# A change to a kernel

A Trainium2 kernel in raw Bass. Each change is traced through the code before it is run; then its result is given, and at the end why.

## The inputs

From the reference program:

~~~python
kernel_name = 'mk_adaln_attn_ffn_d1_seqx_r4_6756a5'
~~~

The reference program's inputs, by name, type and shape:

~~~text
x: float32 [64, 64, 512]
itok_B_0_7: int32 [64]
fside_8xS_0: float32 [8, 64]
itok_B_1_198: int32 [64]
L0_cond_weights: float32 [8, 64, 64]
L0_attn_Wq: float32 [512, 512]
L0_attn_Wk: float32 [512, 512]
L0_attn_Wv: float32 [512, 512]
L0_attn_Wo: float32 [512, 512]
L0_cond2_weights: float32 [200, 64, 64]
L0_ffn_w_up: float32 [1024, 512]
L0_ffn_w_down: float32 [512, 1024]
~~~

## The kernel

This version passes the check below.

~~~python
from contextlib import ExitStack
import concourse.bass as bass
from concourse import mybir
ALU = mybir.AluOpType
ACT = mybir.ActivationFunctionType
AX = mybir.AxisListType
F32 = mybir.dt.float32
F32R = mybir.dt.float32r
BF16 = mybir.dt.bfloat16
I32 = mybir.dt.int32
RADD = bass.bass_isa.ReduceOp.add
P = 128
B, T, D = 64, 64, 512
H, DH = 16, 32
FF = 1024
NPAIR = B // 2
KC = D // P
FC = FF // P
HC = P // DH
GT = 2 * P
UNROLL = 4
MAGIC = 12582912.0
QB = 127.0
EPS = 1e-5
N_CST = H * T + P + P + HC
HALF = 2048
def adaln_attn_ffn(nc, x, idx1, bias_table, idx2, w1, wqT, wkT, wvT, woT, w2, upT, downT, cst, out):
    ctx = ExitStack()
    with ctx:
        def sb(name, shape, dt=F32):
            return ctx.enter_context(nc.sbuf_tensor(name, shape, dt))
        def sem(name):
            return ctx.enter_context(nc.semaphore(name))
        names = ["wk", "wq", "wv", "wo"]
        w_hi = {n: sb(f"{n}_hi", [P, KC, D], F32R) for n in names}
        w_lo = {n: sb(f"{n}_lo", [P, KC, D], F32R) for n in names}
        up_w = sb("up_w", [P, KC, FF], BF16)
        down_w = sb("down_w", [P, FC, D], BF16)
        cst_sb = sb("cst_sb", [P, N_CST])
        alibi = cst_sb[:, 0:H * T].rearrange("p (h k) -> p h k", h=H)
        had = cst_sb[:, H * T:H * T + P]
        ident = cst_sb[:, H * T + P:H * T + 2 * P]
        head_mask = cst_sb[:, H * T + 2 * P:]
        ident_bf = sb("ident_bf", [P, P], BF16)
        idx_sb = sb("idx_sb", [1, 2 * B], I32)
        x_in = sb("x_in", [P, 2, D])
        w1_bd = sb("w1_bd", [P, 2, P])
        bias_in = sb("bias_in", [P, 2, P])
        x_res = sb("x_res", [P, 2, D])
        w2_bd = sb("w2_bd", [P, 2, P])
        h_sum = sb("h_sum", [P, 2, KC, P])
        h_hi = sb("h_hi", [P, 2, KC, GT], F32R)
        h_lo = sb("h_lo", [P, 2, KC, GT], F32R)
        kT = sb("kT", [P, 2, KC, GT])
        qT = sb("qT", [P, 2, KC, GT])
        v = sb("v", [P, UNROLL, D])
        k_bd = sb("k_bd", [P, KC, HC, P])
        s = sb("s", [P, H, T])
        srow = sb("srow", [P, 3, H])
        p_bd = sb("p_bd", [P, H, P])
        pT = sb("pT", [P, 2, HC, P])
        oT_hi = sb("oT_hi", [P, KC, P], F32R)
        oT_lo = sb("oT_lo", [P, KC, P], F32R)
        x1 = sb("x1", [P, 2, D])
        gT = sb("gT", [P, KC, P])
        gT2 = sb("gT2", [P, KC, P])
        y1 = sb("y1", [P, D])
        q1 = sb("q1", [P, D], BF16)
        q1T = sb("q1T", [P, KC, P], BF16)
        hid = sb("hid", [P, 2, FC, P])
        late = sb("late", [P, HALF])
        y2 = late[:, 0:FF]
        q2 = sb("q2", [P, FF], BF16)
        q2T = sb("q2T", [P, FC, P], BF16)
        out_sb = late[:, FF:HALF].rearrange("p (s n) -> p s n", s=2)
        sc1 = sb("sc1", [P, 6])
        sc2 = sb("sc2", [P, 8])
        wsum = sb("wsum", [P, 2, 6])
        banks = [ctx.enter_context(nc.psum_tensor(f"bank{i}", [P, 512], F32)) for i in range(2, 8)]
        ps01 = ctx.enter_context(nc.psum_tensor("bank01", [P, 1024], F32))
        bank = [ps01[:, 0:512], ps01[:, 512:1024]] + [b[:, :] for b in banks]
        s_idx1 = sem("s_idx1")
        s_idx2 = sem("s_idx2")
        s_cst = sem("s_cst")
        s_bd_zero = sem("s_bd_zero")
        s_pbd_zero = sem("s_pbd_zero")
        s_identb = sem("s_identb")
        s_wraw = {n: sem(f"s_{n}_raw") for n in names}
        s_wkhi = sem("s_wkhi")
        s_whi = sem("s_whi")
        s_wlo = sem("s_wlo")
        s_fraw = [sem(f"s_fraw{i}") for i in range(2)]
        a_fsum = sem("a_fsum")
        s_fsum = sem("s_fsum")
        s_ftotal = sem("s_ftotal")
        a_fround = sem("a_fround")
        s_fclip = sem("s_fclip")
        s_fready = sem("s_fready")
        s_cin1 = [sem(f"s_cin1_{i}") for i in range(2)]
        s_cin2 = [sem(f"s_cin2_{i}") for i in range(2)]
        s_stored = [sem(f"s_stored_{i}") for i in range(2)]
        s_h = sem("s_h")
        s_qk = sem("s_qk")
        s_v = sem("s_v")
        s_s = sem("s_s")
        s_pt = sem("s_pt")
        s_pv = sem("s_pv")
        s_wo = sem("s_wo")
        s_g = sem("s_g")
        s_f1 = sem("s_f1")
        s_q1t = sem("s_q1t")
        s_up = sem("s_up")
        s_f2 = sem("s_f2")
        s_q2t = sem("s_q2t")
        s_down = sem("s_down")
        a_hhi = sem("a_hhi")
        a_qk = sem("a_qk")
        a_v = sem("a_v")
        a_exp = sem("a_exp")
        a_pt = sem("a_pt")
        a_kbd = sem("a_kbd")
        a_ohi = sem("a_ohi")
        a_g = sem("a_g")
        a_y1 = sem("a_y1")
        a_relu = sem("a_relu")
        a_sq = sem("a_sq")
        a_y2 = sem("a_y2")
        d_h = sem("d_h")
        d_soft = sem("d_soft")
        d_pn = sem("d_pn")
        d_pt = sem("d_pt")
        d_olo = sem("d_olo")
        d_x1 = sem("d_x1")
        d_q1 = sem("d_q1")
        d_q1c = sem("d_q1c")
        d_q1t = sem("d_q1t")
        d_sq = sem("d_sq")
        d_had = sem("d_had")
        d_q2 = sem("d_q2")
        d_q2c = sem("d_q2c")
        d_q2t = sem("d_q2t")
        d_out = sem("d_out")
        p_hlo = sem("p_hlo")
        p_pn = sem("p_pn")
        p_had = sem("p_had")
        p_g = sem("p_g")
        def peeled_loop(eng, step, last=UNROLL):
            for c in range(UNROLL):
                step(c, c)
            with eng.Fori(1, (NPAIR - last) // UNROLL) as i:
                for c in range(UNROLL):
                    step(i * UNROLL + c, UNROLL + c)
            for c in range(NPAIR - last, NPAIR + 2):
                step(c, c)
        def work(c):
            return c < NPAIR, 1 <= c <= NPAIR, c >= 2, c + 2 < NPAIR, c + 4 < NPAIR
        def ring(c, n):
            return bank[2 + (7 * c + n) % 2]
        def h_bank(c):
            return bank[max(7 - c, 4) if c < UNROLL else 7]
        def pt_bank(k):
            return bank[(4, 7, 4, 5)[k]]
        def ffn_stage(n, half):
            return (hid[:].rearrange("p a b c -> p (a b c)"), late[:, :])[half]
        def ffn_half(n, half):
            return (up_w, down_w)[n][:].rearrange("p a b -> p (a b)")[:, half * HALF:(half + 1) * HALF]
        JOBS = [("wk", m) for m in range(KC)] + [("wq", m) for m in range(KC)]
        block = ctx.enter_context(nc.Block())
        def load_x(eng, p, sl):
            eng.dma_start(x_in[:, sl, :], x[bass.ds(p * P, P), :]).then_inc(s_cin1[sl], 16)
        def load_w1_bias(eng, p, sl):
            for e in range(2):
                b = eng.value_load(idx_sb[0:1, bass.ds(p * 2 + e, 1)], min_val=0, max_val=w1.shape[0] - 1)
                r = slice(e * T, e * T + T)
                eng.dma_start(w1_bd[r, sl, r], w1[bass.ds(b, 1)].rearrange("a c d -> (a c) d")).then_inc(s_cin1[sl], 16)
                eng.dma_start(bias_in[:, sl, r], bias_table[bass.ds(b, 1), :].broadcast_to([P, T])).then_inc(s_cin1[sl], 16)
        @block.sync
        def _(sp):
            sp.dma_start(idx_sb[0:1, 0:B], idx1.rearrange("(a n) -> a n", a=1)).then_inc(s_idx1, 16)
            sp.dma_start(idx_sb[0:1, B:2 * B], idx2.rearrange("(a n) -> a n", a=1)).then_inc(s_idx2, 16)
            def load_cond1(p, c):
                load_x(sp, p, c % 2)
                load_w1_bias(sp, p, c % 2)
            def load_cond2(p, c):
                sl = c % 2
                sp.dma_start(x_res[:, sl, :], x[bass.ds(p * P, P), :]).then_inc(s_cin2[sl], 16)
                for e in range(2):
                    b = sp.value_load(idx_sb[0:1, bass.ds(p * 2 + (e + B), 1)], min_val=0, max_val=w2.shape[0] - 1)
                    r = slice(e * T, e * T + T)
                    sp.dma_start(w2_bd[r, sl, r], w2[bass.ds(b, 1)].rearrange("a c d -> (a c) d")).then_inc(s_cin2[sl], 16)
            def load_ffn_weight(n):
                for half in range(2):
                    stage = ffn_stage(n, half)
                    src = (upT, downT)[n].rearrange("(k p) n -> p k n", p=P)
                    k = src.shape[1] // 2
                    sp.dma_start(stage.rearrange("p (k n) -> p k n", k=k), src[:, half * k:(half + 1) * k, :]).then_inc(s_fraw[n], 16)
            load_x(sp, 0, 0)
            load_x(sp, 1, 1)
            sp.wait_ge(s_idx1, 16)
            sp.wait_ge(s_bd_zero, 1)
            load_w1_bias(sp, 0, 0)
            sp.wait_ge(s_wraw["wq"], 16)
            load_ffn_weight(0)
            for n in range(2, 4):
                sp.wait_ge(d_h, n - 1)
                load_cond1(n, n)
            sp.wait_ge(s_idx2, 16)
            sp.wait_ge(s_bd_zero, 2)
            for n in range(2):
                load_cond2(n, n)
            for n in range(4, 6):
                sp.wait_ge(d_h, n - 1)
                load_cond1(n, n)
            sp.wait_ge(s_fclip, 2)
            load_ffn_weight(1)
            def step(p, c):
                attn, ffn, fin, nxt, cnd = work(c)
                if fin:
                    sl = c % 2
                    sp.wait_ge(d_out, p - 1)
                    sp.dma_start(out[bass.ds((p - 2) * P, P), :], out_sb[:, sl, :]).then_inc(s_stored[sl], 16)
                if nxt:
                    sp.wait_ge(s_g, p + 1)
                    load_cond2(p + 2, c + 2)
                if c + 6 < NPAIR:
                    sp.wait_ge(d_h, p + 5)
                    load_cond1(p + 6, c + 6)
            peeled_loop(sp, step, last=2 * UNROLL)
            sp.wait_ge(s_stored[0], 16 * (NPAIR // 2))
            sp.wait_ge(s_stored[1], 16 * (NPAIR // 2))
        @block.tensor
        def _(pe):
            def cond1(c):
                for m in range(KC):
                    mm = pe.matmul(h_bank(c)[:, m * P:(m + 1) * P], x_in[:, c % 2, m * P:(m + 1) * P],
                                   w1_bd[:, c % 2, :], start=True, stop=True)
                mm.then_inc(s_h, 1)
            def split_product(dst, lhs, rhs):
                parts = [(0, 0), (0, 1), (1, 0)]
                for k in range(KC):
                    for n, (a, b) in enumerate(parts):
                        mm = pe.matmul(dst, lhs(a, k), rhs(b, k), start=(k == 0 and n == 0),
                                       stop=(k == KC - 1 and n == 2))
                return mm
            def qk_job(c_group, job, dst):
                name, m = JOBS[job]
                w, h = (w_hi[name], w_lo[name]), (h_hi, h_lo)
                split_product(dst[:, 0:GT], lambda a, k: w[a][:, k, m * P:(m + 1) * P],
                              lambda b, k: h[b][:, c_group % 2, k, :]).then_inc(s_qk, 1)
            def v_job(c, dst):
                w, h = (w_hi["wv"], w_lo["wv"]), (h_hi, h_lo)
                t = slice((c % 2) * P, (c % 2) * P + P)
                split_product(dst, lambda a, k: h[a][:, (c // 2) % 2, k, t],
                              lambda b, k: w[b][:, k, :]).then_inc(s_v, 1)
            def first_cond1(c):
                pe.wait_ge(s_cin1[c % 2], 80 * (c // 2 + 1))
                cond1(c)
            first_cond1(0)
            first_cond1(1)
            pe.wait_ge(p_hlo, 2)
            for job in range(8):
                if job % KC == 0:
                    pe.wait_ge(s_wlo, job // KC + 1)
                if job >= 2:
                    pe.wait_ge(a_qk, job - 1)
                qk_job(0, job, bank[2 + job % 2])
                if job == 3:
                    first_cond1(2)
                if job == 5:
                    first_cond1(3)
            pe.wait_ge(s_wlo, 3)
            for c in range(2):
                pe.wait_ge(a_qk, 7 + c)
                v_job(c, bank[2 + c])
            def step(p, c):
                attn, ffn, fin, nxt, cnd = work(c)
                grp = c // 2
                if attn:
                    pe.wait_ge(a_kbd, p + 1)
                    if 1 <= c <= NPAIR - 2:
                        pe.wait_ge(a_qk, p * 4 + 8)
                    if c >= 2:
                        pe.wait_ge(a_y2, p - 1)
                    for m in range(KC):
                        for e in range(2):
                            t0 = (c % 2) * P + e * T
                            dst = ps01[e * T:e * T + T, m * HC * T:(m + 1) * HC * T].rearrange("q (h k) -> q h k", h=HC)
                            mm = pe.matmul(dst, qT[:, grp % 2, m, t0:t0 + T], k_bd[:, m, :, e * T:e * T + T],
                                           start=True, stop=True)
                        if m % 2 == 1:
                            mm.then_inc(s_s, 1)
                if fin:
                    pe.wait_ge(d_q2t, p - 1)
                    if c == 2:
                        pe.wait_ge(s_fready, 4)
                    for k in range(FC):
                        mm = pe.matmul(ring(c, 0), q2T[:, k, :], down_w[:, k, :], start=(k == 0), stop=(k == FC - 1))
                    mm.then_inc(s_down, 1)
                if ffn:
                    pe.wait_ge(p_g, p * 4)
                    for m in range(KC):
                        mm = pe.matmul(bank[5][:, m * P:(m + 1) * P], gT[:, m, :], had, start=True, stop=True)
                    mm.then_inc(s_f1, 1)
                if nxt:
                    if c == 0:
                        pe.wait_ge(a_v, 2)
                    if c % 2 == 0:
                        pe.wait_ge(p_hlo, p + 4)
                    qk_job(grp + 1, (c % 2) * 4, ring(c, 1))
                    if c >= 2:
                        pe.wait_ge(d_out, p - 1)
                    v_job(c + 2, ring(c, 2))
                if ffn:
                    pe.wait_ge(d_q1c, p)
                    if c == 1:
                        pe.wait_ge(s_identb, 1)
                    q1_ps = bank[6].bitcast(BF16)
                    for m in range(KC):
                        mm = pe.transpose(q1_ps[:, m * P:(m + 1) * P], q1[:, m * P:(m + 1) * P], ident_bf[:, :])
                    mm.then_inc(s_q1t, 1)
                if nxt:
                    pe.wait_ge(a_qk, p * 4 + 9)
                    qk_job(grp + 1, (c % 2) * 4 + 1, ring(c, 3))
                if ffn:
                    pe.wait_ge(d_q1t, p)
                    if c == 1:
                        pe.wait_ge(s_fready, 2)
                    for m in range(FC):
                        dst = bank[4 + m // 4][:, (m % 4) * P:(m % 4 + 1) * P]
                        for k in range(KC):
                            mm = pe.matmul(dst, up_w[:, k, m * P:(m + 1) * P], q1T[:, k, :],
                                           start=(k == 0), stop=(k == KC - 1))
                        if m % 4 == 3:
                            mm.then_inc(s_up, 1)
                def p_transpose(k):
                    if k % 2 == 0:
                        pe.wait_ge(d_pn, p * 2 + k // 2 + 1)
                        pe.wait_ge(p_pn, p * 2 + k // 2 + 1)
                    if k == 0 and ffn:
                        pe.wait_ge(a_relu, p * 2 - 1)
                    if k == 1:
                        pe.wait_ge(d_h, min(c, NPAIR - UNROLL) - c + p + UNROLL)
                    if k == 3 and ffn:
                        pe.wait_ge(a_relu, p * 2)
                    for n in range(HC):
                        mm = pe.transpose(pt_bank(k)[:, n * P:(n + 1) * P], p_bd[:, HC * k + n, :], ident)
                    mm.then_inc(s_pt, 1)
                def pv(k):
                    if k == 0:
                        pe.wait_ge(d_pt, p + 1)
                    else:
                        pe.wait_ge(a_pt, p * 3 + k)
                    for n in range(HC):
                        mm = pe.matmul(bank[6][n * DH:(n + 1) * DH, k * P:(k + 1) * P],
                                       v[:, c % UNROLL, (HC * k + n) * DH:(HC * k + n + 1) * DH],
                                       pT[:, k % 2, n, :], start=True, stop=True)
                    return mm
                if attn:
                    p_transpose(0)
                    p_transpose(1)
                if nxt:
                    pe.wait_ge(a_v, p + 3)
                    qk_job(grp + 1, (c % 2) * 4 + 2, ring(c, 4))
                if attn:
                    pv(0)
                    pv(1)
                    p_transpose(2)
                    p_transpose(3)
                if cnd:
                    pe.wait_ge(s_cin1[c % 2], (p - c % 2) * 40 + 240)
                    cond1(c + 4)
                if attn:
                    pv(2)
                    pv(3).then_inc(s_pv, 1)
                if ffn:
                    pe.wait_ge(d_had, p * 6)
                    for m in range(FC):
                        mm = pe.matmul(ps01[:, m * P:(m + 1) * P], hid[:, 1, m, :], had, start=True, stop=True)
                    mm.then_inc(s_f2, 1)
                if attn:
                    pe.wait_ge(a_ohi, p + 1)
                    pe.wait_ge(d_olo, p + 1)
                    if nxt:
                        pe.wait_ge(a_qk, p * 4 + 10)
                    if c == 0:
                        pe.wait_ge(s_wlo, 4)
                    w, o = (w_hi["wo"], w_lo["wo"]), (oT_hi, oT_lo)
                    split_product(ring(c, 5), lambda a, k: o[a][:, k, :], lambda b, k: w[b][:, k, :]).then_inc(s_wo, 1)
                if nxt:
                    pe.wait_ge(a_qk, p * 4 + 11)
                    qk_job(grp + 1, (c % 2) * 4 + 3, ring(c, 6))
                if attn:
                    pe.wait_ge(d_x1, p + 1)
                    for m in range(KC):
                        mm = pe.matmul(bank[4][:, m * P:(m + 1) * P], x1[:, c % 2, m * P:(m + 1) * P],
                                       w2_bd[:, c % 2, :], start=True, stop=True)
                    mm.then_inc(s_g, 1)
                if ffn:
                    pe.wait_ge(d_q2c, p)
                    q2_ps = bank[6].bitcast(BF16)
                    for m in range(FC):
                        mm = pe.transpose(q2_ps[:, m * P:(m + 1) * P], q2[:, m * P:(m + 1) * P], ident_bf[:, :])
                    mm.then_inc(s_q2t, 1)
            peeled_loop(pe, step)
        @block.scalar
        def _(act):
            stages = {"wk": k_bd, "wq": p_bd, "wv": v, "wo": qT}
            def flat(t):
                return t[:].rearrange("p a b c -> p (a b c)" if len(t.shape) == 4 else "p a b -> p (a b)")
            def load_w(name, src):
                act.dma_start(flat(stages[name]).rearrange("p (k n) -> p k n", k=KC),
                              src.rearrange("(k p) n -> p k n", p=P)).then_inc(s_wraw[name], 16)
            def split_w(name):
                act.wait_ge(s_wraw[name], 16)
                act.activation(flat(w_hi[name]), flat(stages[name]), ACT.Copy).then_inc(s_whi, 1)
            def copy_hi(p, c):
                act.wait_ge(d_h, p + 1)
                act.activation(h_hi[:, (c // 2) % 2, :, (c % 2) * P:(c % 2) * P + P], h_sum[:, c % 2],
                               ACT.Copy).then_inc(a_hhi, 1)
            def copy_qk(count, c_group, job, src):
                act.wait_ge(s_qk, count)
                name, m = JOBS[job]
                act.activation((kT if name == "wk" else qT)[:, c_group % 2, m, :], src[:, 0:GT], ACT.Copy).then_inc(a_qk, 1)
            def copy_v(p, c, src):
                act.wait_ge(s_v, p + 1)
                act.activation(v[:, c % UNROLL, :], src, ACT.Copy).then_inc(a_v, 1)
            def spread_k(c, heads):
                t = slice((c % 2) * P, (c % 2) * P + P)
                for h in heads:
                    ins = act.activation(k_bd[:, :, h, :], kT[:, (c // 2) % 2, :, t], ACT.Copy, scale=head_mask[:, h:h + 1])
                if heads[-1] == HC - 1:
                    ins.then_inc(a_kbd, 1)
            def w_abs_sum(n, half):
                act.wait_ge(s_fraw[n], 32)
                act.activation(ffn_half(n, half), ffn_stage(n, half), ACT.Abs, accum_out=wsum[:, n, half:half + 1]).then_inc(a_fsum, 1)
            def w_round(n, half):
                act.wait_ge(s_fsum, 3 * n + 3)
                st = ffn_stage(n, half)
                act.activation(st, st, ACT.Copy, bias=MAGIC, scale=wsum[:, n, 4:5]).then_inc(a_fround, 1)
            load_w("wk", wkT)
            act.wait_ge(s_idx1, 16)
            act.wait_ge(s_bd_zero, 1)
            load_w1_bias(act, 1, 1)
            act.wait_ge(s_wraw["wk"], 16)
            for name, src in (("wq", wqT), ("wv", wvT), ("wo", woT)):
                load_w(name, src)
            act.dma_start(cst_sb[:, :], cst).then_inc(s_cst, 16)
            for c in range(2):
                copy_hi(c, c)
            split_w("wq")
            split_w("wv")
            copy_qk(1, 0, 0, bank[2])
            split_w("wo")
            for job in range(1, 4):
                copy_qk(job + 1, 0, job, bank[2 + job % 2])
            act.wait_ge(s_cst, 16)
            act.wait_ge(s_wlo, 1)
            act.wait_ge(a_qk, 4)
            spread_k(0, range(HC))
            act.wait_ge(s_wlo, 4)
            for job in range(4, 8):
                copy_qk(job + 1, 0, job, bank[2 + job % 2])
                if job in (4, 5):
                    w_abs_sum(0, job - 4)
                if job in (5, 6):
                    copy_hi(job - 3, job - 3)
            act.wait_ge(s_wlo, 3)
            copy_v(0, 0, bank[2])
            w_round(0, 0)
            copy_v(1, 1, bank[3])
            w_round(0, 1)
            def step(p, c):
                attn, ffn, fin, nxt, cnd = work(c)
                grp = c // 2
                spread = attn and c + 1 < NPAIR
                if spread:
                    act.wait_ge(s_s, p * 2 + 2)
                    if c % 2 == 1:
                        act.wait_ge(a_qk, p * 4 + 8)
                    spread_k(c + 1, range(1))
                if c == 1:
                    w_round(1, 0)
                if attn:
                    act.wait_ge(d_soft, p * 14 + 3)
                    act.activation(s[:, 0:8, :], s[:, 0:8, :], ACT.Exp).then_inc(a_exp, 1)
                if c == 1:
                    w_round(1, 1)
                if spread:
                    spread_k(c + 1, range(1, 2))
                if attn:
                    act.wait_ge(d_soft, p * 14 + 6)
                    act.activation(s[:, 8:16, :], s[:, 8:16, :], ACT.Exp).then_inc(a_exp, 1)
                if nxt:
                    copy_qk(p * 4 + 9, grp + 1, (c % 2) * 4, ring(c, 1))
                if ffn:
                    act.wait_ge(d_q1, p * 5 - 1)
                    act.activation(y1[:, :], bank[5], ACT.Copy, bias=MAGIC, scale=sc1[:, 3:4]).then_inc(a_y1, 1)
                if spread:
                    spread_k(c + 1, range(2, HC))
                if nxt:
                    copy_v(p + 2, c + 2, ring(c, 2))
                    copy_qk(p * 4 + 10, grp + 1, (c % 2) * 4 + 1, ring(c, 3))
                if c == 1:
                    act.wait_ge(s_fclip, 4)
                if ffn:
                    for n in range(2):
                        hf = hid[:, 0, 4 * n:4 * n + 4, :].rearrange("p a b -> p (a b)")
                        act.wait_ge(s_up, p * 2 + (n - 1))
                        act.activation(hf, bank[4 + n], ACT.Relu).then_inc(a_relu, 1)
                    act.wait_ge(a_relu, p * 2)
                    act.activation(hf, hf, ACT.Square).then_inc(a_sq, 1)
                def copy_pt(k):
                    act.wait_ge(s_pt, p * 4 + k + 1)
                    act.activation(pT[:, k % 2].rearrange("p a b -> p (a b)"), pt_bank(k), ACT.Copy).then_inc(a_pt, 1)
                if attn:
                    copy_pt(1)
                if nxt:
                    copy_qk(p * 4 + 11, grp + 1, (c % 2) * 4 + 2, ring(c, 4))
                if attn:
                    copy_pt(2)
                    copy_pt(3)
                    act.wait_ge(s_pv, p + 1)
                    act.activation(oT_hi[:].rearrange("p a b -> p (a b)"), bank[6], ACT.Copy).then_inc(a_ohi, 1)
                if c == 0:
                    w_abs_sum(1, 0)
                    w_abs_sum(1, 1)
                if cnd:
                    copy_hi(p + 4, c + 4)
                if ffn:
                    act.wait_ge(d_q2, p * 7 - 1)
                    act.activation(y2, ps01[:, :], ACT.Copy, bias=MAGIC, scale=sc2[:, 4:5]).then_inc(a_y2, 1)
                if nxt:
                    copy_qk(p * 4 + 12, grp + 1, (c % 2) * 4 + 3, ring(c, 6))
                if attn:
                    act.wait_ge(s_g, p + 1)
                    act.activation(gT[:].rearrange("p a b -> p (a b)"), bank[4], ACT.Copy).then_inc(a_g, 1)
            peeled_loop(act, step)
        @block.vector
        def _(dve):
            dve.memset(w1_bd[:], 0.0).then_inc(s_bd_zero, 1)
            dve.memset(w2_bd[:], 0.0).then_inc(s_bd_zero, 1)
            stages = {"wk": k_bd, "wq": p_bd, "wv": v, "wo": qT}
            def flat(t):
                return t[:].rearrange("p a b c -> p (a b c)" if len(t.shape) == 4 else "p a b -> p (a b)")
            def split_w(n):
                name = names[n]
                if n > 0:
                    dve.wait_ge(s_whi, n)
                dve.tensor_tensor(flat(w_lo[name]), flat(stages[name]), flat(w_hi[name]).bitcast(F32),
                                  ALU.subtract).then_inc(s_wlo, 1)
            def add_bias(p, c):
                dve.wait_ge(s_h, p + 1)
                b = bias_in[:, c % 2, :].unsqueeze(1).broadcast_to([P, KC, P])
                dve.tensor_tensor(h_sum[:, c % 2], h_bank(c).rearrange("p (k t) -> p k t", k=KC), b, ALU.add).then_inc(d_h, 1)
            def w_scale(n):
                dve.wait_ge(a_fsum, 2 * n + 2)
                dve.tensor_tensor(wsum[:, n, 5:6], wsum[:, n, 0:1], wsum[:, n, 1:2], ALU.add).then_inc(s_fsum, 1)
                dve.wait_ge(s_ftotal, n + 1)
                dve.tensor_scalar(wsum[:, n, 3:4], wsum[:, n, 2:3], 1.0 / (D * FF), EPS, ALU.mult, ALU.max).then_inc(s_fsum, 1)
                dve.wait_ge(s_fsum, 3 * n + 2)
                dve.reciprocal(wsum[:, n, 4:5], wsum[:, n, 3:4]).then_inc(s_fsum, 1)
            def ternary(n):
                for half in range(2):
                    dve.wait_ge(a_fround, 2 * n + half + 1)
                    dve.tensor_scalar(ffn_half(n, half), ffn_stage(n, half), MAGIC, -1.0, ALU.subtract, ALU.max).then_inc(s_fclip, 1)
                for half in range(2):
                    w = ffn_half(n, half)
                    dve.wait_ge(s_fclip, 2 * n + half + 1)
                    dve.tensor_scalar(w, w, 1.0, None, ALU.min).then_inc(s_fready, 1)
            dve.wait_ge(s_wraw["wk"], 16)
            dve.tensor_copy(flat(w_hi["wk"]), flat(stages["wk"])).then_inc(s_wkhi, 1)
            dve.wait_ge(s_wkhi, 1)
            split_w(0)
            add_bias(0, 0)
            add_bias(1, 1)
            split_w(1)
            split_w(2)
            split_w(3)
            for c in range(2, 4):
                dve.wait_ge(p_hlo, c - 1)
                add_bias(c, c)
            dve.wait_ge(s_cst, 16)
            dve.tensor_copy(ident_bf[:, :], ident).then_inc(s_identb, 1)
            w_scale(0)
            def step(p, c):
                attn, ffn, fin, nxt, cnd = work(c)
                def softmax(half, part):
                    hs = slice(8 * half, 8 * half + 8)
                    c0 = p * 14 + 3 * half
                    if part == 0:
                        dve.wait_ge(s_s, p * 2 + half + 1)
                        dve.scalar_tensor_tensor(s[:, hs, :].rearrange("p h k -> p (h k)"), bank[half], DH ** -0.5,
                                                 alibi[:, hs, :].rearrange("p h k -> p (h k)"), ALU.mult, ALU.add).then_inc(d_soft, 1)
                    elif part == 1:
                        dve.wait_ge(d_soft, c0 + 1)
                        dve.tensor_reduce(srow[:, 0, hs], s[:, hs, :], AX.X, ALU.max).then_inc(d_soft, 1)
                    else:
                        dve.wait_ge(d_soft, c0 + 2)
                        dve.tensor_tensor(s[:, hs, :], s[:, hs, :], srow[:, 0, hs].unsqueeze(2).broadcast_to([P, 8, T]),
                                          ALU.subtract).then_inc(d_soft, 1)
                def exp_sum(half):
                    hs = slice(8 * half, 8 * half + 8)
                    dve.wait_ge(a_exp, p * 2 + half + 1)
                    dve.tensor_reduce(srow[:, 1, hs], s[:, hs, :], AX.X, ALU.add).then_inc(d_soft, 2)
                def normalize(half):
                    hs = slice(8 * half, 8 * half + 8)
                    c0 = p * 14 + 6 + 4 * half
                    dve.wait_ge(d_soft, c0 + 2)
                    dve.reciprocal(srow[:, 2, hs], srow[:, 1, hs]).then_inc(d_soft, 2)
                    dve.wait_ge(d_soft, c0 + 4)
                    dve.tensor_tensor(p_bd[0:T, hs, 0:T], s[0:T, hs, :], srow[0:T, 2, hs].unsqueeze(2).broadcast_to([T, 8, T]),
                                      ALU.mult).then_inc(d_pn, 1)
                def butterfly(st, chunks):
                    w = 1 << st
                    sv = hid[:, st % 2, chunks].rearrange("p (a two w) t -> p a two w t", two=2, w=w)
                    dv = hid[:, (st + 1) % 2, chunks].rearrange("p (a two w) t -> p a two w t", two=2, w=w)
                    for n, op in enumerate((ALU.add, ALU.subtract)):
                        dve.tensor_tensor(dv[:, :, n], sv[:, :, 0], sv[:, :, 1], op).then_inc(d_had, 1)
                if fin:
                    dve.wait_ge(s_q2t, p - 1)
                    dve.tensor_scalar(q2T[:].rearrange("p a b -> p (a b)"), bank[6].bitcast(BF16), -QB, None,
                                      ALU.max).then_inc(d_q2t, 1)
                if attn:
                    for half in range(2):
                        for part in range(3):
                            softmax(half, part)
                if c < 2:
                    ternary(c)
                if fin:
                    sl = c % 2
                    dve.wait_ge(s_down, p - 1)
                    if c >= 4:
                        dve.wait_ge(s_stored[sl], (p - 2 - sl) * 8)
                    dve.scalar_tensor_tensor(out_sb[:, sl, :], ring(c, 0), sc2[:, 5:6], x1[:, sl, :],
                                             ALU.mult, ALU.add).then_inc(d_out, 1)
                if ffn:
                    dve.wait_ge(s_f1, p)
                    dve.tensor_reduce(sc1[:, 0:1], bank[5], AX.X, ALU.max, apply_absolute_value=True).then_inc(d_q1, 1)
                    dve.wait_ge(d_q1, p * 5 - 4)
                    dve.tensor_scalar(sc1[:, 1:2], sc1[:, 0:1], D ** -0.5, EPS, ALU.mult, ALU.max).then_inc(d_q1, 1)
                    dve.wait_ge(d_q1, p * 5 - 3)
                    dve.reciprocal(sc1[:, 2:3], sc1[:, 1:2]).then_inc(d_q1, 1)
                    dve.wait_ge(d_q1, p * 5 - 2)
                    dve.tensor_scalar(sc1[:, 3:4], sc1[:, 2:3], QB, D ** -0.5, ALU.mult, ALU.mult).then_inc(d_q1, 1)
                    dve.tensor_scalar(sc1[:, 4:5], sc1[:, 1:2], wsum[:, 0, 3:4], 1.0 / QB, ALU.mult, ALU.mult).then_inc(d_q1, 1)
                if attn:
                    exp_sum(0)
                if ffn:
                    dve.wait_ge(a_y1, p)
                    dve.tensor_scalar(q1[:, :], y1[:, :], MAGIC, QB, ALU.subtract, ALU.min).then_inc(d_q1c, 1)
                if attn:
                    if c == 0:
                        dve.wait_ge(s_pbd_zero, 1)
                    normalize(0)
                    exp_sum(1)
                if ffn:
                    dve.wait_ge(s_q1t, p)
                    dve.tensor_scalar(q1T[:].rearrange("p a b -> p (a b)"), bank[6].bitcast(BF16)[:, 0:D], -QB, None,
                                      ALU.max).then_inc(d_q1t, 1)
                if attn:
                    normalize(1)
                if ffn:
                    hf = hid[:, 0, 0:4, :].rearrange("p a b -> p (a b)")
                    dve.wait_ge(a_relu, p * 2 - 1)
                    dve.tensor_tensor(hf, hf, hf, ALU.mult).then_inc(d_sq, 1)
                if attn:
                    dve.wait_ge(s_pt, p * 4 + 1)
                    dve.tensor_copy(pT[:, 0].rearrange("p a b -> p (a b)"), pt_bank(0)).then_inc(d_pt, 1)
                if ffn:
                    dve.wait_ge(a_sq, p)
                    butterfly(0, slice(4, 8))
                    dve.wait_ge(d_had, p * 6 - 4)
                    butterfly(1, slice(4, 8))
                    dve.wait_ge(d_had, p * 6 - 2)
                    dve.wait_ge(p_had, p * 4)
                    butterfly(2, slice(0, 8))
                if cnd:
                    dve.wait_ge(p_hlo, p + 3)
                    add_bias(p + 4, c + 4)
                if attn:
                    dve.wait_ge(a_ohi, p + 1)
                    dve.tensor_tensor(oT_lo[:].rearrange("p a b -> p (a b)"), bank[6],
                                      oT_hi[:].rearrange("p a b -> p (a b)").bitcast(F32), ALU.subtract).then_inc(d_olo, 1)
                if ffn:
                    dve.wait_ge(s_f2, p)
                    dve.tensor_reduce(sc2[:, 0:1], ps01[:, :], AX.X, ALU.max, apply_absolute_value=True).then_inc(d_q2, 1)
                    dve.wait_ge(d_q1, p * 5)
                    dve.tensor_scalar(sc2[:, 1:2], sc1[:, 4:5], sc1[:, 4:5], FF ** -0.5, ALU.mult, ALU.mult).then_inc(d_q2, 1)
                    dve.wait_ge(d_q2, p * 7 - 5)
                    dve.tensor_scalar(sc2[:, 2:3], sc2[:, 0:1], sc2[:, 1:2], EPS, ALU.mult, ALU.max).then_inc(d_q2, 1)
                    dve.wait_ge(d_q2, p * 7 - 4)
                    dve.reciprocal(sc2[:, 3:4], sc2[:, 2:3]).then_inc(d_q2, 1)
                    dve.wait_ge(d_q2, p * 7 - 3)
                    dve.tensor_scalar(sc2[:, 4:5], sc2[:, 3:4], sc2[:, 1:2], QB, ALU.mult, ALU.mult).then_inc(d_q2, 2)
                    dve.tensor_scalar(sc2[:, 5:6], sc2[:, 2:3], wsum[:, 1, 3:4], 1.0 / QB, ALU.mult, ALU.mult).then_inc(d_q2, 1)
                if attn:
                    dve.wait_ge(s_wo, p + 1)
                    dve.wait_ge(s_cin2[c % 2], (p - c % 2) * 24 + 48)
                    dve.tensor_tensor(x1[:, c % 2, :], ring(c, 5), x_res[:, c % 2, :], ALU.add).then_inc(d_x1, 1)
                if ffn:
                    dve.wait_ge(a_y2, p)
                    dve.tensor_scalar(q2[:, :], y2, MAGIC, QB, ALU.subtract, ALU.min).then_inc(d_q2c, 1)
                if c == 0:
                    w_scale(1)
            peeled_loop(dve, step)
        @block.gpsimd
        def _(pool):
            def split_lo(p, c):
                pool.wait_ge(a_hhi, p + 1)
                dst = (slice(None), (c // 2) % 2, slice(None), slice((c % 2) * P, (c % 2) * P + P))
                pool.tensor_tensor(h_lo[dst], h_sum[:, c % 2], h_hi[dst].bitcast(F32), ALU.subtract).then_inc(p_hlo, 1)
            def butterflies(src, dst, st, done):
                w = 1 << st
                sv = src.rearrange("p (a two w) t -> p a two w t", two=2, w=w)
                dv = dst.rearrange("p (a two w) t -> p a two w t", two=2, w=w)
                for n, op in enumerate((ALU.add, ALU.subtract)):
                    pool.tensor_tensor(dv[:, :, n], sv[:, :, 0], sv[:, :, 1], op).then_inc(done, 1)
            split_lo(0, 0)
            split_lo(1, 1)
            pool.wait_ge(s_wlo, 2)
            pool.memset(p_bd[:], 0.0).then_inc(s_pbd_zero, 1)
            split_lo(2, 2)
            split_lo(3, 3)
            pool.wait_ge(s_fsum, 1)
            pool.partition_all_reduce(wsum[:, 0, 2:3], wsum[:, 0, 5:6], P, RADD).then_inc(s_ftotal, 1)
            pool.wait_ge(s_ftotal, 1)
            def step(p, c):
                attn, ffn, fin, nxt, cnd = work(c)
                if attn:
                    if c == 0:
                        pool.wait_ge(s_pbd_zero, 1)
                    else:
                        pool.wait_ge(p_g, p * 4)
                    for half in range(2):
                        hs = slice(8 * half, 8 * half + 8)
                        pool.wait_ge(d_soft, p * 14 + 10 + 4 * half)
                        pool.tensor_tensor(p_bd[T:P, hs, T:P], s[T:P, hs, :], srow[T:P, 2, hs].unsqueeze(2).broadcast_to([T, 8, T]),
                                           ALU.mult).then_inc(p_pn, 1)
                    pool.wait_ge(p_pn, p * 2 + 2)
                if c == 0:
                    pool.wait_ge(s_fsum, 4)
                    pool.partition_all_reduce(wsum[:, 1, 2:3], wsum[:, 1, 5:6], P, RADD).then_inc(s_ftotal, 1)
                    pool.wait_ge(s_ftotal, 2)
                if ffn:
                    pool.wait_ge(d_sq, p)
                    butterflies(hid[:, 0, 0:4], hid[:, 1, 0:4], 0, p_had)
                    pool.wait_ge(p_had, p * 4 - 2)
                    butterflies(hid[:, 1, 0:4], hid[:, 0, 0:4], 1, p_had)
                if cnd:
                    split_lo(p + 4, c + 4)
                if attn:
                    pool.wait_ge(a_g, p + 1)
                    butterflies(gT[:], gT2[:], 0, p_g)
                    pool.wait_ge(p_g, p * 4 + 2)
                    butterflies(gT2[:], gT[:], 1, p_g)
            peeled_loop(pool, step)
_ORDER = ["x", "itok_B_0_7", "fside_8xS_0", "itok_B_1_198", "L0_cond_weights", "L0_attn_Wq", "L0_attn_Wk",
          "L0_attn_Wv", "L0_attn_Wo", "L0_cond2_weights", "L0_ffn_w_up", "L0_ffn_w_down"]
_TRANSPOSED = {"L0_attn_Wq", "L0_attn_Wk", "L0_attn_Wv", "L0_attn_Wo", "L0_ffn_w_up", "L0_ffn_w_down"}
def _constants():
    import numpy as np
    slopes = 0.5 ** (np.arange(1, H + 1, dtype=np.float32) * np.float32(8.0 / H))
    q, k = np.arange(P)[:, None] % T, np.arange(T)[None, :]
    bias = np.where(k <= q, 1.0, 0.0)[:, None, :] * slopes[None, :, None] * (k - q)[:, None, :]
    bias = np.where((k <= q)[:, None, :], bias, -1e30).reshape(P, H * T)
    had = np.ones((1, 1))
    while had.shape[0] < P:
        had = np.block([[had, had], [had, -had]])
    mask = (np.arange(P)[:, None] // DH == np.arange(HC)[None, :])
    return np.concatenate([bias, had, np.eye(P), mask], axis=1).astype(np.float32)
def kernel(**inputs):
    import numpy as _np
    import concourse.bacc as _bacc
    from concourse import mybir as _mybir
    from concourse.bass_utils import run_bass_kernel_spmd as _run
    nc = _bacc.Bacc("TRN2", target_bir_lowering=False, num_devices=1)
    arrays, args = {}, []
    def give(name, a):
        arrays[name] = a
        args.append(nc.dram_tensor(name, a.shape, _mybir.dt.from_np(a.dtype), kind="ExternalInput").ap())
    for name in _ORDER:
        a = _np.asarray(inputs[name])
        if name == "x":
            a = a.reshape(B * T, D)
        if name in _TRANSPOSED:
            a = a.T
        give(f"in_{name}_dram", _np.ascontiguousarray(a))
    give("constants_dram", _constants())
    o = nc.dram_tensor("out_0_dram", (B * T, D), F32, kind="ExternalOutput").ap()
    adaln_attn_ffn(nc, *args, o)
    r = _run(nc, [arrays], core_ids=[0])
    return r.results[0]["out_0_dram"].reshape(B, T, D)
~~~

## The check

Each version is built for the chip and then run in the instruction-level simulator with its race detector on. The run must end, and the outputs must be finite and agree with the reference within bounds. A version can fail by a data race, a semaphore race, a deadlock, NaN or inf, wrong values, a read of memory that it has not written, or a refusal by the build. The simulator fills memory that was never written with NaN and refuses most reads of bytes that still belong to an earlier tile. The race detector takes semaphore waits and drains, with what follows from them, as order. Queue order serves between TensorE's matmuls and transposes, except in the row-tile case below; on another engine it does not order a compute instruction's write after an earlier compute instruction's read, whatever the distance. It also counts as data races, when nothing orders them, two engines on one PSUM bank and 32-partition quadrant, reads included; two matmuls from different row tiles of one tiling mode into one bank and quadrant; and two Pool instructions in which different Q7 cores both read or both write the same 16 partitions, the cores being counted from each operand's start partition. A wait on an engine's compute instruction covers its earlier compute instructions. Most reads of SBUF or PSUM bytes last written under another tensor's name are refused, padding included.

## Change 1, to the kernel above

~~~diff
--- before.py
+++ after.py
@@ -199,11 +199,11 @@
             sp.wait_ge(s_idx1, 16)
             sp.wait_ge(s_bd_zero, 1)
             load_w1_bias(sp, 0, 0)
-            sp.wait_ge(s_wraw["wq"], 16)
-            load_ffn_weight(0)
             for n in range(2, 4):
                 sp.wait_ge(d_h, n - 1)
                 load_cond1(n, n)
+                if n == 2:
+                    load_ffn_weight(0)
             sp.wait_ge(s_idx2, 16)
             sp.wait_ge(s_bd_zero, 2)
             for n in range(2):
@@ -264,20 +264,16 @@
                 if job >= 2:
                     pe.wait_ge(a_qk, job - 1)
                 qk_job(0, job, bank[2 + job % 2])
-                if job == 3:
+                if job == 4:
                     first_cond1(2)
-                if job == 5:
+                if job == 6:
                     first_cond1(3)
-            pe.wait_ge(s_wlo, 3)
-            for c in range(2):
-                pe.wait_ge(a_qk, 7 + c)
-                v_job(c, bank[2 + c])
             def step(p, c):
                 attn, ffn, fin, nxt, cnd = work(c)
                 grp = c // 2
                 if attn:
                     pe.wait_ge(a_kbd, p + 1)
-                    if 1 <= c <= NPAIR - 2:
+                    if c <= NPAIR - 2:
                         pe.wait_ge(a_qk, p * 4 + 8)
                     if c >= 2:
                         pe.wait_ge(a_y2, p - 1)
@@ -289,6 +285,10 @@
                                            start=True, stop=True)
                         if m % 2 == 1:
                             mm.then_inc(s_s, 1)
+                if c == 0:
+                    pe.wait_ge(s_wlo, 3)
+                    v_job(0, ring(0, 1))
+                    v_job(1, ring(0, 2))
                 if fin:
                     pe.wait_ge(d_q2t, p - 1)
                     if c == 2:
@@ -303,10 +303,12 @@
                     mm.then_inc(s_f1, 1)
                 if nxt:
                     if c == 0:
-                        pe.wait_ge(a_v, 2)
+                        pe.wait_ge(a_v, 1)
                     if c % 2 == 0:
                         pe.wait_ge(p_hlo, p + 4)
                     qk_job(grp + 1, (c % 2) * 4, ring(c, 1))
+                    if c == 0:
+                        pe.wait_ge(a_v, 2)
                     if c >= 2:
                         pe.wait_ge(d_out, p - 1)
                     v_job(c + 2, ring(c, 2))
@@ -377,18 +379,20 @@
                     for m in range(FC):
                         mm = pe.matmul(ps01[:, m * P:(m + 1) * P], hid[:, 1, m, :], had, start=True, stop=True)
                     mm.then_inc(s_f2, 1)
+                def last_qk():
+                    pe.wait_ge(a_qk, p * 4 + 11)
+                    qk_job(grp + 1, (c % 2) * 4 + 3, ring(c, 6))
+                if c == 0:
+                    last_qk()
                 if attn:
                     pe.wait_ge(a_ohi, p + 1)
                     pe.wait_ge(d_olo, p + 1)
                     if nxt:
                         pe.wait_ge(a_qk, p * 4 + 10)
-                    if c == 0:
-                        pe.wait_ge(s_wlo, 4)
                     w, o = (w_hi["wo"], w_lo["wo"]), (oT_hi, oT_lo)
                     split_product(ring(c, 5), lambda a, k: o[a][:, k, :], lambda b, k: w[b][:, k, :]).then_inc(s_wo, 1)
-                if nxt:
-                    pe.wait_ge(a_qk, p * 4 + 11)
-                    qk_job(grp + 1, (c % 2) * 4 + 3, ring(c, 6))
+                if nxt and c > 0:
+                    last_qk()
                 if attn:
                     pe.wait_ge(d_x1, p + 1)
                     for m in range(KC):
@@ -464,11 +468,6 @@
                     w_abs_sum(0, job - 4)
                 if job in (5, 6):
                     copy_hi(job - 3, job - 3)
-            act.wait_ge(s_wlo, 3)
-            copy_v(0, 0, bank[2])
-            w_round(0, 0)
-            copy_v(1, 1, bank[3])
-            w_round(0, 1)
             def step(p, c):
                 attn, ffn, fin, nxt, cnd = work(c)
                 grp = c // 2
@@ -478,18 +477,22 @@
                     if c % 2 == 1:
                         act.wait_ge(a_qk, p * 4 + 8)
                     spread_k(c + 1, range(1))
-                if c == 1:
-                    w_round(1, 0)
+                if c == 0:
+                    w_round(0, 0)
                 if attn:
                     act.wait_ge(d_soft, p * 14 + 3)
                     act.activation(s[:, 0:8, :], s[:, 0:8, :], ACT.Exp).then_inc(a_exp, 1)
-                if c == 1:
-                    w_round(1, 1)
+                if c == 0:
+                    act.wait_ge(s_wlo, 3)
+                    copy_v(0, 0, ring(0, 1))
                 if spread:
                     spread_k(c + 1, range(1, 2))
                 if attn:
                     act.wait_ge(d_soft, p * 14 + 6)
                     act.activation(s[:, 8:16, :], s[:, 8:16, :], ACT.Exp).then_inc(a_exp, 1)
+                if c == 0:
+                    copy_v(1, 1, ring(0, 2))
+                    w_round(0, 1)
                 if nxt:
                     copy_qk(p * 4 + 9, grp + 1, (c % 2) * 4, ring(c, 1))
                 if ffn:
@@ -529,11 +532,15 @@
                 if ffn:
                     act.wait_ge(d_q2, p * 7 - 1)
                     act.activation(y2, ps01[:, :], ACT.Copy, bias=MAGIC, scale=sc2[:, 4:5]).then_inc(a_y2, 1)
+                if c == 0:
+                    w_round(1, 0)
                 if nxt:
                     copy_qk(p * 4 + 12, grp + 1, (c % 2) * 4 + 3, ring(c, 6))
                 if attn:
                     act.wait_ge(s_g, p + 1)
                     act.activation(gT[:].rearrange("p a b -> p (a b)"), bank[4], ACT.Copy).then_inc(a_g, 1)
+                if c == 0:
+                    w_round(1, 1)
             peeled_loop(act, step)
         @block.vector
         def _(dve):
@@ -621,11 +628,9 @@
                     dve.tensor_scalar(q2T[:].rearrange("p a b -> p (a b)"), bank[6].bitcast(BF16), -QB, None,
                                       ALU.max).then_inc(d_q2t, 1)
                 if attn:
-                    for half in range(2):
-                        for part in range(3):
-                            softmax(half, part)
-                if c < 2:
-                    ternary(c)
+                    for part in range(3):
+                        softmax(0, part)
+                    softmax(1, 0)
                 if fin:
                     sl = c % 2
                     dve.wait_ge(s_down, p - 1)
@@ -633,6 +638,9 @@
                         dve.wait_ge(s_stored[sl], (p - 2 - sl) * 8)
                     dve.scalar_tensor_tensor(out_sb[:, sl, :], ring(c, 0), sc2[:, 5:6], x1[:, sl, :],
                                              ALU.mult, ALU.add).then_inc(d_out, 1)
+                if attn:
+                    softmax(1, 1)
+                    softmax(1, 2)
                 if ffn:
                     dve.wait_ge(s_f1, p)
                     dve.tensor_reduce(sc1[:, 0:1], bank[5], AX.X, ALU.max, apply_absolute_value=True).then_inc(d_q1, 1)
@@ -659,6 +667,8 @@
                                       ALU.max).then_inc(d_q1t, 1)
                 if attn:
                     normalize(1)
+                if c < 2:
+                    ternary(c)
                 if ffn:
                     hf = hid[:, 0, 0:4, :].rearrange("p a b -> p (a b)")
                     dve.wait_ge(a_relu, p * 2 - 1)
@@ -697,11 +707,11 @@
                     dve.wait_ge(s_wo, p + 1)
                     dve.wait_ge(s_cin2[c % 2], (p - c % 2) * 24 + 48)
                     dve.tensor_tensor(x1[:, c % 2, :], ring(c, 5), x_res[:, c % 2, :], ALU.add).then_inc(d_x1, 1)
+                if c == 0:
+                    w_scale(1)
                 if ffn:
                     dve.wait_ge(a_y2, p)
                     dve.tensor_scalar(q2[:, :], y2, MAGIC, QB, ALU.subtract, ALU.min).then_inc(d_q2c, 1)
-                if c == 0:
-                    w_scale(1)
             peeled_loop(dve, step)
         @block.gpsimd
         def _(pool):
~~~

### Trace

**Step 1. Hunks in order.**
- SP: the `s_wraw["wq"]` wait is dropped; `load_ffn_weight(0)` (writes `hid`, `late`; `s_fraw[0]`) moves after `load_cond1(2,2)`.
- PE prologue: `first_cond1(2)/(3)` move to jobs 4/6 (banks 5, 4); `v_job(0)/(1)` leave the prologue with their `s_wlo` 3 and `a_qk` 7/8 waits.
- PE step: the `a_qk` wait now includes c=0; v_jobs come after the scores in `ring(0,1)`, `ring(0,2)`; the `a_v` wait is split into 1 and 2.
- PE: at c=0 `last_qk` goes before the wo product; the `s_wlo` 4 wait is removed.
- ACT: `copy_v(0/1)` and `w_round(0,*)` move into step 0; `w_round(1,*)` moves from step 1 to the end of step 0.
- DVE: the output op moves between `softmax(1,0)` and `softmax(1,1)`; `ternary(c)` goes after `normalize(1)`; `w_scale(1)` moves ahead of the q2 op.

**Step 2. SP load.** Can the load hit live bytes? `hid` and `late` have no earlier user. The dropped wait guarded no buffer that SP touches; ACT keeps its own `s_wraw` waits. SP waits `d_h` 1, loads cond 2, loads the weights, then waits `d_h` 2. Both `d_h` values come from `add_bias(0/1)`, which need `s_h` and, ahead of them on DVE, `s_wraw["wk"]`. ACT's `w_abs_sum(0,0)` waits `s_fraw` 32, which is both halves in full, so no partial count can meet it.

**Step 3. PE prologue.** Job 4 waits `a_qk` 3, then cond1(2) goes to bank 5; job 6 waits `a_qk` 5, then cond1(3) goes to bank 4. ACT: copy 5, abs; copy 6, abs, `copy_hi(2)` (d_h 3); copy 7, `copy_hi(3)` (d_h 4); copy 8. Could `copy_hi(2)` block job 6? Job 6 needs `a_qk` 5, issued earlier, and cond1(2) is already queued ahead of job 5. `copy_hi(3)` follows copy 7 of job 6, and cond1(3) sits right after job 6; job 7 needs `a_qk` 6. There is no cycle. Bank 4 is next written by `p_transpose(0)`, which waits `d_pn` 1, after `add_bias(3)` on DVE; bank 5 follows at k=3.

**Step 4. v_jobs at c=0.** `ring(0,1)` is bank 2+1%2 = 3 and `ring(0,2)` is bank 2. Job 7 used bank 3 and job 6 bank 2; step 0 now waits `a_qk` 0*4+8 = 8, so both are evacuated. `s_wlo` 3 covers `w_lo["wv"]`, and `w_hi["wv"]` through DVE's `s_whi` wait. `h_lo` for chunks 0 and 1 is covered by `p_hlo` 2.

Then `a_v` 1 frees bank 3 for qk job 9 and `a_v` 2 frees bank 2 for `v_job(2)`. Next, `a_qk` 9 guards bank 3 (ring 3) and `a_v` 3 guards bank 2 (ring 4). ACT copies use the same rings, with `s_v` 1, 2, 3 in order.

Is `h_hi` slot 0 overwritten while `v_job(0)` reads it? `copy_hi(4)` waits `d_h` 5, from `s_h` 5, from `cond1(4)`, which PE issues after both v_jobs; matmuls complete in program order per the Trainium skill's TensorE page. `split_lo(4)` follows `a_hhi` 5.

`v` was the stage for wv: ACT's `s_wlo` 3 precedes `copy_v`. `pv(0)` follows PE's waits for `a_v` 2 and 3.

**Step 5. `last_qk` and the dropped `s_wlo` 4.** `ring(0,6)` is bank 2, last read by copy 11 from ring 4, and `a_qk` 11 guards it. The wo product goes to bank 3, last read by copy 10; `a_qk` 10 holds. At c=1, `ring(1,1)` is bank 2: copy 12 must be done, and `a_qk` 12 is waited before the scores. `ring(1,2)` is bank 3, read by the x1 add; PE waited `d_x1` 1.

Who orders `w_lo["wo"]` now? ACT executes `act.wait_ge(s_wlo, 4)` before copies 5..8, and PE waits `a_qk` 8; the chain carries it. For c>0, `nxt and c > 0` restores the old order, Fori steps included.

**Step 6. ACT and DVE weight pipeline, n=0.** `w_round(0,0)` waits `s_fsum` 3. DVE's `w_scale(0)` is in its prologue; it needs `a_fsum` 2 (ACT prologue) and `s_ftotal` 1 (Pool, after `split_lo(3)`, from `a_hhi` 4). It resolves before any step-0 result is needed. The in-place write after the abs read is ordered through `a_fsum` → `s_fsum`. `w_round(0,1)` needs `s_v` 2 ahead of it, and PE's v_jobs wait on nothing later. DVE's `ternary(0)` after `normalize(1)` waits `a_fround` 1, 2, both issued after `Exp` 1. PE's `p_transpose(0)` needs `d_pn`, already given. The sequence advances.

**Step 7. n=1.** SP reloads `hid`/`late` after `s_fclip` 2, when both stage reads are over. `w_abs_sum(1,*)` then runs late in ACT's step 0. `w_round(1,0)` waits `s_fsum` 6, from `w_scale(1)` after x1, from `s_wo` 1. Does `s_wo` need copy 12, which sits behind `w_round(1,0)`? The old PE order had `last_qk` after wo; either way wo needs only `a_qk` 11 and 10, `a_ohi`, and `d_olo`, all earlier on ACT and DVE. x1's `s_cin2[0]` 48 comes from SP's prologue, before its `s_fclip` wait. Pool gives `s_ftotal` 2 after `s_fsum` 4. No cycle appears. `w_round(1,1)` follows the gT copy, whose `s_g` needs only `d_x1` 1.

In step 1, `ternary(1)` waits `a_fround` 3, 4. ACT's `s_fclip` 4 wait precedes Relu into `hid`. Before `ternary(1)` DVE needs `a_y1`, `s_q1t` and the exps, all ahead of that wait on ACT and PE. PE's up product waits `s_fready` 2, given in step 0; the down product at c=2 waits 4. y2 writes `late` after `s_fclip` 4, and the c=2 `out_sb` write follows DVE's own `s_fclip` 3 and 4 waits.

**Step 8. Moved output op.** `d_soft` at p=0: 1, 2, 3, then 4, then (1,1) waits 4, (1,2) waits 5, giving 6; exp_sum makes 8. The counts are unchanged. The output waits `s_down`, and PE's down follows the scores and `d_q2t`, issued earlier on DVE; nothing there needs `softmax(1,1)`. At c=30 and 31 no `v_job` waits `d_out`; x1 overwrites the slot the output read. The later `d_soft` waits on (1,1) and after cover that earlier DVE read, so the move tightens it.

**Step 9. Weighing.** No operand, buffer or space changes. The riskiest access is PE's `v_job(0)` into bank 3 together with its read of `h` slot 0; the `a_qk` 8 wait, now including c=0, closes the bank, and `s_h` 5 → `d_h` 5 closes the slot. The likeliest hang, `w_round(1,0)` ahead of copy 12, is closed by wo needing only `a_qk` 11. The forecast is a pass.

Verdict before the run: it passes the check (chance of passing: 88 in 100).

### Result

The version passed the check.

## Why change 1 passed

A near version failed with a data race:

~~~text
RaceCondition: Single-core race (core 0)
READ(qT) without proper synchronization with prior op WRITE(qT) which is Activation instruction #28, but this READ is only synchronized with Activation instructions through #25.
Prior Instruction I-4173 : ACT Activation wait:S[s_qk]>=7 out=[dt.float32@qT_set+512:[[2048, 128], [1, 256]]] in=[dt.float32@bank2_set:[[512, 128], [1, 256]], 0, 1, 0] func=ActivationFunctionType.Copy  update:S[a_qk]++1
[cut]
~~~

From that version to this one:

~~~diff
--- before.py
+++ after.py
@@ -274,5 +274,5 @@
                 if attn:
                     pe.wait_ge(a_kbd, p + 1)
-                    if 1 <= c <= NPAIR - 2:
+                    if c <= NPAIR - 2:
                         pe.wait_ge(a_qk, p * 4 + 8)
                     if c >= 2:
@@ -288,5 +288,4 @@
                 if c == 0:
                     pe.wait_ge(s_wlo, 3)
-                    pe.wait_ge(a_qk, 8)
                     v_job(0, ring(0, 1))
                     v_job(1, ring(0, 2))
@@ -630,9 +629,7 @@
                                       ALU.max).then_inc(d_q2t, 1)
                 if attn:
-                    for half in range(2):
-                        for part in range(3):
-                            softmax(half, part)
-                if c == 1:
-                    ternary(1)
+                    for part in range(3):
+                        softmax(0, part)
+                    softmax(1, 0)
                 if fin:
                     sl = c % 2
@@ -642,4 +639,7 @@
                     dve.scalar_tensor_tensor(out_sb[:, sl, :], ring(c, 0), sc2[:, 5:6], x1[:, sl, :],
                                              ALU.mult, ALU.add).then_inc(d_out, 1)
+                if attn:
+                    softmax(1, 1)
+                    softmax(1, 2)
                 if ffn:
                     dve.wait_ge(s_f1, p)
@@ -668,6 +668,6 @@
                 if attn:
                     normalize(1)
-                if c == 0:
-                    ternary(0)
+                if c < 2:
+                    ternary(c)
                 if ffn:
                     hf = hid[:, 0, 0:4, :].rearrange("p a b -> p (a b)")
@@ -692,6 +692,4 @@
                     dve.tensor_tensor(oT_lo[:].rearrange("p a b -> p (a b)"), bank[6],
                                       oT_hi[:].rearrange("p a b -> p (a b)").bitcast(F32), ALU.subtract).then_inc(d_olo, 1)
-                if c == 0:
-                    w_scale(1)
                 if ffn:
                     dve.wait_ge(s_f2, p)
@@ -710,4 +708,6 @@
                     dve.wait_ge(s_cin2[c % 2], (p - c % 2) * 24 + 48)
                     dve.tensor_tensor(x1[:, c % 2, :], ring(c, 5), x_res[:, c % 2, :], ALU.add).then_inc(d_x1, 1)
+                if c == 0:
+                    w_scale(1)
                 if ffn:
                     dve.wait_ge(a_y2, p)
~~~

The fragile place is the score matmuls of step 0, those with m=2 and 3. At c=0 the scores read `qT[:, grp % 2, m, t0:t0 + T]`, whose chunks m=0..3 ACT copies as jobs 4..7, raising `a_qk` to 8. In PE's job loop the last wait is `a_qk` 6 (job 7), and `a_kbd` 1 comes from `spread_k(0, ...)`, issued before those copies. In the passing kernel the prologue waited `a_qk` 7 and 8 ahead of the v_jobs; this change removes them. `if c <= NPAIR - 2:` restores the wait, `a_qk` 8 at c=0, before the scores.

The near version kept `if 1 <= c <= NPAIR - 2:` and put `pe.wait_ge(a_qk, 8)` after the scores, before `v_job(0, ring(0, 1))`. Its message shows the gap: the write waits `s_qk` 7, is the `qT` copy at offset 512 (m=2), and is ACT instruction #28, while the read is ordered only through #25. The code fits: the copy for job 5 (`a_qk` 6), then an Abs, `copy_hi(2)`, then the job 6 copy are three ACT instructions apart. The message settles the pair's write; the read is likely the m=2 score matmul.

The rule, from the check and the message: a cross-engine read needs a wait covering that write.

On a chip. No chip run of this version is shown, and a pass in the simulator leaves that open.

The trace in hindsight. The forecast was right. Step 4 cited the deciding wait, "step 0 now waits `a_qk` 0*4+8 = 8", but only for evacuating banks; Step 9 repeated "closes the bank". The `qT` read, which the near version lost, was never examined.

Step 6 is false: "both issued after `Exp` 1". `w_round(0,0)` stands before the first Exp, so `a_fround` 1 precedes it; only `a_fround` 2 comes later. No cycle follows.

Step 8 is false: "on (1,1) and after". At p=2, the first step with an output op, `softmax(1,1)` waits `d_soft` 32, raised by `softmax(1,0)` ahead of that op; the wait of 33 in `softmax(1,2)` is the first to cover it.

Step 9 is false: "No operand, buffer or space changes". `v_job(0)` and `v_job(1)` wrote `bank[2]` and `bank[3]` in the prologue; in `ring(0, 1)` and `ring(0, 2)` they write banks 3 and 2. Step 4 had checked the new banks, so no fault follows.

The pass settles the hang doubt of Step 7 in the simulator.

To carry over. When a block with semaphore waits moves behind other work on its engine, list every later read those waits also covered, as the `a_qk` waits before the v_jobs covered the scores' `qT` read, and check that a wait still precedes each.
